# A change to a kernel

A Trainium2 kernel in raw Bass. Each change is traced through the code before it is run; then its result is given, and at the end why.

## The inputs

From the reference program:

~~~python
kernel_name = 'mk_gnn_resnorm_d4_gnn_r8_0bc39b'
~~~

The reference program's inputs, by name, type and shape:

~~~text
x: float32 [12500, 128]
src: int32 [200000]
dst: int32 [200000]
edge_type_4: int32 [200000]
edge_weight: float32 [200000]
edge_weight1: float32 [200000, 1]
L0_gnn_W: float32 [128, 128]
L0_gnn_b: float32 [128]
L1_gnn_W_res: float32 [128, 128]
L1_gnn_W_msg: float32 [257, 128]
L1_gnn_b_msg: float32 [128]
L1_gnn_W_upd: float32 [256, 128]
L1_gnn_b_upd: float32 [128]
L2_gnn_Wq: float32 [128, 128]
L2_gnn_bq: float32 [128]
L2_gnn_Wk: float32 [128, 128]
L2_gnn_bk: float32 [128]
L2_gnn_Wv: float32 [128, 128]
L2_gnn_bv: float32 [128]
L2_gnn_Wr: float32 [128, 128]
L2_gnn_br: float32 [128]
L3_gnn_weight: float32 [5, 128, 128]
L3_gnn_bias: float32 [5, 128]
~~~

## The kernel

This version passes the check below. Parts that the changes do not touch are left out, as marked.

~~~python
from contextlib import ExitStack
import concourse.bass as bass
import numpy as np
from concourse import mybir
F32, BF16, I32, U32 = mybir.dt.float32, mybir.dt.bfloat16, mybir.dt.int32, mybir.dt.uint32
ALU, ACT, AX = mybir.AluOpType, mybir.ActivationFunctionType, mybir.AxisListType
P = 128
D = 128
N, E = 12500, 200000
QUAD = 4
QE = QUAD * P
TILES = 16
QUADS = TILES // QUAD
GE = TILES * P
GROUPS = -(-E // GE)
EP = GROUPS * GE
NT = EP // P
NB = -(-N // P)
NP = NB * P
STEP = 7
STEPS = NB // STEP
# ... lines 22 to 28 stand in the diff
def made(n):
    return n + 1
def free(n):
    return n - 1
def landed(k, dmas):
    return 16 * dmas * (k + 1)
def landed_before(k, dmas):
    return 16 * dmas * k
def any_yet(count):
    return not isinstance(count, int) or count > 0
# ... lines 39 to 71 left out
        for stage, lead in stages:
# ... lines 73 to 88 left out
        for stage, lag in stages:
# ... lines 90 to 103 left out
def pool_wait(pool, sem, value):
    pool.wait_ge(sem, value)
    pool.nop(nofuse=True)
class Memory:
# ... lines 108 to 110 left out
    def sb(self, name, shape, dt=F32):
        return self.ctx.enter_context(self.nc.sbuf_tensor(f"{self.phase}_{name}", shape, dt))
    def ps(self, name, shape):
        return self.ctx.enter_context(self.nc.psum_tensor(f"{self.phase}_{name}_psum", shape, F32))
    def sem(self, name):
        self.sems.append(self.nc.alloc_semaphore(name=f"{self.phase}_{name}"))
        return self.sems[-1]
# ... lines 118 to 123 left out
def edge_row(v, after, row, edge, part, part2):
# ... lines 125 to 128 left out
    after(v.tensor_tensor(row, part, part2, ALU.bitwise_or))
def by_step(flat, n):
    return flat.rearrange("(b p) f -> p b f", p=P)[:, bass.ds(n * STEP, STEP), :]
def row_to_all(row, n):
    return row[0:1, bass.ds(n * GE, GE)].broadcast_to([P, GE])
def prologue(nc, a, t, keep):
    with ExitStack() as ctx:
        m = Memory(nc, ctx, "pro")
        cur, prev, src = m.sb("cur", [GROUPS, GE], I32), m.sb("prev", [GROUPS, GE], I32), m.sb("src", [GROUPS, GE], I32)
        place, inside = m.sb("place", [GROUPS, GE]), m.sb("inside", [GROUPS, GE])
        same, far, seed = m.sb("same", [GROUPS, GE], BF16), m.sb("far", [GROUPS, GE], BF16), m.sb("seed", [GROUPS, GE], BF16)
# ... lines 140 to 146 stand in the diff
        tile_ix = m.sb("tileix", [P, FB], U32)
        stage = m.sb("stage", [P, 2, FSTEP], U32)
        rows = m.sb("rows", [P, 2, FSTEP, P], I32)
        junk2 = m.sb("junk2", [P, P])
        rs_next = m.sb("rsnext", [P, NB])
        edge, part, part2 = (m.sb(x, [P, NB], I32) for x in ("edge", "part", "part2"))
        zero = m.sb("zero", [P, TILES * D])
# ... lines 154 to 159 stand in the diff
        block = ctx.enter_context(nc.Block())
        ROWS_READY = 3
# ... lines 162 to 170 stand in the diff
            sp.dma_start(inside[:, :], a["inside"]).then_inc(edges_in, 16)
            sp.dma_start(src[:, :], a["src_flat"].rearrange("(g e) -> g e", e=GE)).then_inc(more_in, 16)
            sp.dma_start(typ[:, :], a["typ_pt"]).then_inc(more_in, 16)
            sp.dma_start(keep.src_ix[:, :], a["src_pt"].bitcast(U32)).then_inc(more_in, 16)
            sp.wait_ge(rows_ready, ROWS_READY)
            sp.dma_start(t["same"].rearrange("o (g e) -> (o g) e", e=GE), same[:, :]).then_inc(stored, 16)
            sp.dma_start(t["far"].rearrange("o (g e) -> (o g) e", e=GE), far[:, :]).then_inc(stored, 16)
            sp.dma_start(t["seed"].rearrange("o (g e) -> (o g) e", e=GE), seed[:, :]).then_inc(stored, 16)
            sp.dma_start(t["digits"].rearrange("d (g e) -> g d e", e=GE), digits[:, :, :]).then_inc(stored, 16)
            sp.wait_ge(counted, 1)
            with nc.allow_non_contiguous_dma("a node's number per partition"):
                sp.dma_start(t["rs"][0:FB * P].rearrange("(b p) -> p b", p=P), rs[:, :]).then_inc(rs_out, 16)
                sp.wait_ge(rs_out, 16)
                sp.dma_start(rs_next[:, :], t["rs"][1:1 + NP].rearrange("(b p) -> p b", p=P)).then_inc(rs_in, 16)
            sp.wait_ge(stored, 16 * 4)
# ... lines 186 to 199 stand in the diff
                pool_wait(pool, staged, made(n))
                for c in range(FSTEP):
                    pool.indirect_dma_start(out=rows[:, h, c, :], out_offset=None, in_=a["dst_tiles"][:, :], in_offset=bass.IndirectOffsetOnAxis(ap=stage[:, h, c:c + 1], axis=0)).then_inc(rows_in[h], 16)
            skewed(pool, FB // FSTEP, gather, lambda n, h, k: None)
        @block.vector
        def _(v):
            steps = 0
            def after(ins):
                nonlocal steps
                ins.then_inc(dve, 1)
# ... lines 210 to 215 stand in the diff
            after(v.tensor_scalar(starts[:, :], same[:, :], -1.0, 1.0, ALU.mult, ALU.add))
            after(v.tensor_tensor(starts[:, :], starts[:, :], place[:, :], ALU.mult))
            v.tensor_tensor_scan(seed[:, :], inside[:, :], starts[:, :], 0.0, ALU.mult, ALU.max).then_inc(rows_ready, 1)
            v.wait_ge(more_in, 16 * 3)
            after(v.tensor_scalar(digit[:, :], src[:, :], 7, None, ALU.logical_shift_right))
            after(v.tensor_copy(digits[:, 0, :], digit[:, :]))
# ... lines 222 to 236 stand in the diff
                for c in range(FSTEP):
                    counted_one = v.tensor_scalar(junk2[:, :], rows[:, h, c, :], nid[:, bass.ds(n * FSTEP + c, 1)], 0.0, ALU.is_lt, ALU.add, accum_out=within[:, bass.ds(n * FSTEP + c, 1)])
                    counted_one.then_inc(within_made, 1)
                    v.wait_ge(within_made, FSTEP * n + c + 1)
            skewed(v, FB // FSTEP, to_stage, count)
            v.scalar_tensor_tensor(rs[:, :], tile_of[:, :], float(P), within[:, :], ALU.mult, ALU.add).then_inc(counted, 1)
            v.wait_ge(rs_in, 16)
            v.wait_ge(counted, 1)
            after(v.tensor_tensor(keep.has[:, :], rs_next[:, :], rs[:, 0:NB], ALU.is_gt))
            after(v.tensor_scalar(edge[:, :], rs_next[:, :], -1.0, 0.0, ALU.add, ALU.max))
# ... lines 247 to 253 left out
def seed_tiles(nc, t, keep, phase):
    with ExitStack() as ctx:
        m = Memory(nc, ctx, phase)
        rows = m.sb("rows", [GROUPS, TILES, D])
        gathered, stored = m.sem("gathered"), m.sem("stored")
        block = ctx.enter_context(nc.Block())
        firsts = t["seeds"][0:EP, :].rearrange("(g p t) f -> g p t f", p=P, t=TILES)[:, 0, :, :]
        @block.gpsimd
        def _(pool):
            for c in range(TILES):
                pool.indirect_dma_start(out=rows[:, c, :], out_offset=None, in_=t["nodes"][:, :], in_offset=bass.IndirectOffsetOnAxis(ap=keep.first_ix[:, c:c + 1], axis=0)).then_inc(gathered, 16)
        @block.sync
        def _(sp):
            sp.wait_ge(gathered, 16 * TILES)
            sp.dma_start(firsts, rows[:, :, :]).then_inc(stored, 16)
            sp.wait_ge(stored, 16)
def node_phase(nc, a, t, keep, layer, out):
    ins = [["x"], ["x", "acc0", "acc1", "acc2", "acc3"], ["own", "upd"], ["own"], ["own"]][layer]
    cat = [D, 4 * D, 4 * D, 5 * D, 0][layer]
    own = [None, 2 * D, 3 * D, 4 * D, None][layer]
# ... lines 274 to 281 left out
    if layer in (2, 3, 4):
        ins = [f"own{layer - 1}" if x == "own" else x for x in ins]
    outs = [(f"own{layer}" if x == "own" else x, c, w) for x, c, w in outs]
    with ExitStack() as ctx:
        m = Memory(nc, ctx, f"node{layer}")
        xin = [m.sb(f"in_{x}", [P, 2, STEP, D]) for x in ins]
        xh = m.sb("xh", [P, 2, STEP, D])
        last_ix, seed_ix = m.sb("last_ix", [P, 2, STEP], U32), m.sb("seed_ix", [P, 2, STEP], U32)
        if got:
            res = m.sb("res", [P, 2, STEP, got])
            resT = m.sb("resT", [P, STEP * P])
        if norm:
            stats, mv = m.sb("stats", [P, STEP, 6]), m.sb("mv", [P, STEP, 2])
            dev, inv = m.sb("dev", [P, STEP]), m.sb("inv", [P, STEP])
# ... lines 296 to 301 stand in the diff
            w, bias = m.sb("w", [P, cat]), m.sb("bias", [P, cat])
            xT = m.sb("xT", [P, 2, STEP * P])
            res_out = m.sb("out", [P, 2, STEP, cat])
            mm_ps = [m.ps(f"mm{i}", [P, 1024 if cat > 512 else 512]) for i in range(2)]
        tr_ps = m.ps("tr", [P, 1024])
        weights_in = m.sem("weights_in")
        in_landed = [m.sem("in_landed0"), m.sem("in_landed1")]
        res_landed = [m.sem("res_landed0"), m.sem("res_landed1")]
        out_landed = [m.sem("out_landed0"), m.sem("out_landed1")]
        seeds_landed = [m.sem("seeds_landed0"), m.sem("seeds_landed1")]
        last_ix_made, seed_ix_made = m.sem("last_ix_made"), m.sem("seed_ix_made")
        xh_made, tr_made, xT_made = (m.sem(x) for x in ("xh_made", "tr_made", "xT_made"))
        mm_made, mm_used, dev_made, mv_made, dve = (m.sem(x) for x in ("mm_made", "mm_used", "dev_made", "mv_made", "dve"))
        pre_made, preT_made, upd_made, res_masked = (m.sem(x) for x in ("pre_made", "preT_made", "upd_made", "res_masked"))
        block = ctx.enter_context(nc.Block())
        n_out = len(outs) if outs else 1
        n_weights = (2 if cat else 0) + (layer == 2)
        @block.sync
        def _(sp):
            if cat:
                sp.dma_start(w[:, :], a[f"w{layer}"]).then_inc(weights_in, 16)
                sp.dma_start(bias[:, :], a[f"b{layer}"].rearrange("(o c) -> o c", o=1).broadcast_to([P, cat])).then_inc(weights_in, 16)
            if layer == 2:
                sp.dma_start(wupd[:, :], a["w_upd"]).then_inc(weights_in, 16)
            def load(n, h, k):
                if any_yet(free(n)):
                    sp.wait_ge(xh_made, free(n))
                for x, to in zip(ins, xin):
                    sp.dma_start(to[:, h, :, :], by_step(t[x], n)).then_inc(in_landed[h], 16)
            def store(n, h, k):
                if cat:
                    sp.wait_ge(mm_used, STEP * (n + 1))
                    for x, c, wd in outs:
                        sp.dma_start(by_step(t[x], n), res_out[:, h, :, c:c + wd]).then_inc(out_landed[h], 16)
# ... lines 336 to 342 left out
        def _(pool):
            table = {2: "sum1", 3: "sum2", 4: "max3"}.get(layer)
            def gather(n, h, k):
                pool_wait(pool, last_ix_made, made(n))
                if any_yet(free(n)):
                    pool_wait(pool, pre_made if layer == 2 else xh_made, free(n))
                for b in range(STEP):
                    pool.indirect_dma_start(out=res[:, h, b, :], out_offset=None, in_=t[table][:, :], in_offset=bass.IndirectOffsetOnAxis(ap=last_ix[:, h, b:b + 1], axis=0)).then_inc(res_landed[h], 16)
            def scatter(n, h, k):
                pool_wait(pool, seed_ix_made, made(n))
                pool_wait(pool, mm_used, STEP * (n + 1))
                for b in range(STEP):
                    pool.indirect_dma_start(out=t["seeds"][:, :], out_offset=bass.IndirectOffsetOnAxis(ap=seed_ix[:, h, b:b + 1], axis=0), in_=res_out[:, h, b, seeded:seeded + D], in_offset=None).then_inc(seeds_landed[h], 16)
            if got or seeded is not None:
                stepped(pool, ([(gather, 3)] if got else []) + ([(scatter, 0)] if seeded is not None else []))
            if seeded is not None:
                for h in range(2):
                    pool_wait(pool, seeds_landed[h], landed(STEPS // 2 - 1, STEP))
        @block.tensor
        def _(pe):
            if n_weights:
                pe.wait_ge(weights_in, 16 * n_weights)
            def update(n, h, k):
                pe.wait_ge(res_masked, made(n))
                if any_yet(free(n)):
                    pe.wait_ge(xT_made, free(n))
                for b in range(STEP):
                    mm = pe.transpose(tr_ps[:, b * P:(b + 1) * P], res[:, h, b, :], keep.ident[:, :])
                mm.then_inc(pre_made, 1)
                pe.wait_ge(preT_made, made(n))
                if any_yet(free(n)):
                    pe.wait_ge(xh_made, free(n))
                for b in range(STEP):
                    mm = pe.matmul(upd_ps[h][:, b * P:(b + 1) * P], resT[:, b * P:(b + 1) * P], wupd[:, :], start=True, stop=True)
                mm.then_inc(upd_made, 1)
            def turn(n, h, k):
                pe.wait_ge(xh_made, made(n))
                if any_yet(made(n - 1)):
                    pe.wait_ge(xT_made, made(n - 1))
                for b in range(STEP):
                    mm = pe.transpose(tr_ps[:, b * P:(b + 1) * P], xh[:, h, b, :], keep.ident[:, :])
                mm.then_inc(tr_made, 1)
            def multiply(n, h, k):
                pe.wait_ge(xT_made, made(n))
                for b in range(STEP):
                    if any_yet(STEP * n + b - 1):
                        pe.wait_ge(mm_used, STEP * n + b - 1)
                    slot = mm_ps[(h * STEP + b) % 2]
                    rows = xT[:, h, b * P:(b + 1) * P]
                    mm = pe.matmul(slot[:, 0:min(cat, 512)], rows, w[:, 0:min(cat, 512)], start=True, stop=own is None or own >= 512)
                    if own is not None and own < 512:
                        mm = pe.matmul(slot[:, own:own + D], rows, keep.ident[:, :], start=False, stop=True)
                    if cat > 512:
                        pe.matmul(slot[:, 512:cat], rows, w[:, 512:cat], start=True, stop=False)
                        mm = pe.matmul(slot[:, own:own + D], rows, keep.ident[:, :], start=False, stop=True)
                    mm.then_inc(mm_made, 1)
            if cat:
                stepped(pe, [(multiply, 0)] + ([(update, 2)] if layer == 2 else []) + [(turn, 1)])
        @block.scalar
        def _(act):
            def last_indices(n, h, k):
                if any_yet(landed_before(k, STEP)):
                    act.wait_ge(res_landed[h], landed_before(k, STEP))
                act.copy(last_ix[:, h, :], keep.last_ix[:, bass.ds(n * STEP, STEP)]).then_inc(last_ix_made, 1)
            def seed_indices(n, h, k):
                if any_yet(landed_before(k, STEP)):
                    act.wait_ge(seeds_landed[h], landed_before(k, STEP))
                act.copy(seed_ix[:, h, :], keep.seed_ix[:, bass.ds(n * STEP, STEP)]).then_inc(seed_ix_made, 1)
# ... lines 411 to 414 left out
                act.copy(resT[:, :], tr_ps[:, 0:STEP * P]).then_inc(preT_made, 1)
            def root_and_copy(n, h, k):
                if norm:
                    act.wait_ge(mv_made, made(n))
                    act.activation(dev[:, :], mv[:, :, 1], ACT.Sqrt, bias=keep.eps[:, :]).then_inc(dev_made, 1)
                if cat:
                    act.wait_ge(tr_made, made(n))
# ... lines 422 to 431 stand in the diff
            done = 0
            def after(ins, n):
                nonlocal done
                ins.then_inc(dve, 1)
                done += 1
                v.wait_ge(dve, chain * n + done)
            def mask(n, h, k):
                v.wait_ge(res_landed[h], landed(k, STEP))
                return v.tensor_tensor(res[:, h, :, :], res[:, h, :, :], has_of(n).broadcast_to([P, STEP, D]), ALU.mult)
# ... lines 441 to 444 left out
            def normalise(n, h, k):
# ... lines 446 to 487 left out
                else:
                    if any_yet(landed_before(k, n_out)):
                        v.wait_ge(out_landed[h], landed_before(k, n_out))
# ... lines 491 to 494 left out
            def add_bias(n, h, k):
                if any_yet(landed_before(k, n_out)):
                    v.wait_ge(out_landed[h], landed_before(k, n_out))
                if seeded is not None:
                    if any_yet(landed_before(k, STEP)):
                        v.wait_ge(seeds_landed[h], landed_before(k, STEP))
                for b in range(STEP):
                    v.wait_ge(mm_made, STEP * n + b + 1)
                    v.tensor_tensor(res_out[:, h, b, :], mm_ps[(h * STEP + b) % 2][:, 0:cat], bias[:, :], ALU.add).then_inc(mm_used, 1)
# ... lines 504 to 507 left out
def edges_sum0(nc, a, t, keep):
    with ExitStack() as ctx:
        m = Memory(nc, ctx, "edge0")
        seeds, seed = m.sb("seeds", [P, 2, TILES, D]), m.sb("seed", [P, 2, GE], BF16)
# ... lines 512 to 520 left out
        consts_in, place_value_made = m.sem("consts_in"), m.sem("place_value_made")
        edges_in = [m.sem(f"edges_in{h}") for h in range(2)]
        spread_made, src_made, equal_made, masked_made, dup_made, row_made, weighted_made, sum_made, sums_made, ix_made, ix_step = (
            m.sem(x) for x in ("spread_made", "src_made", "equal_made", "masked_made", "dup_made", "row_made", "weighted_made", "sum_made",
                               "sums_made", "ix_made", "ix_step"))
        added = [m.sem(f"added{k}") for k in range(ACCS)]
        block = ctx.enter_context(nc.Block())
# ... lines 528 to 531 left out
        def _(sp):
            for to, of in ((lower, a["lower"]), (trash, a["trash"]), (place_value_in, a["place_value"])):
                sp.dma_start(to[:, :], of).then_inc(consts_in, 16)
            def load(n, h, k):
                if any_yet(QUADS * free(n)):
                    sp.wait_ge(weighted_made, QUADS * free(n))
                sp.dma_start(seed[:, h, :], row_to_all(t["seed"], n)).then_inc(edges_in[h], 16)
                sp.dma_start(digits[:, h, :], t["digits"][:, bass.ds(n * GE, GE)]).then_inc(edges_in[h], 16)
                sp.dma_start(w[:, h, :], a["w_pt"][:, bass.ds(n * TILES, TILES)]).then_inc(edges_in[h], 16)
            def load_seeds(n, h, k, j):
                if any_yet(QUADS * (n - 2) + j + 1):
                    sp.wait_ge(row_made, QUADS * (n - 2) + j + 1)
                sp.dma_start(seeds[:, h, j * QUAD:(j + 1) * QUAD, :].rearrange("p t f -> p (t f)"), by_group(t["seeds"][0:EP, :], n)[:, j * QUAD * D:(j + 1) * QUAD * D]).then_inc(edges_in[h], 16)
            pipelined(sp, [(load_seeds, 0), (at_group(load), 0)])
        @block.gpsimd
        def _(pool):
            def add(n, h, k, j):
                if j == 0:
                    pool_wait(pool, ix_made, made(n))
                pool_wait(pool, sums_made, QUADS * n + j + 1)
                for c in range(QUAD):
                    e = j * QUAD + c
                    if any_yet(16 * (PER_ACC * n + e // ACCS)):
                        pool_wait(pool, added[e % ACCS], 16 * (PER_ACC * n + e // ACCS))
                    pool.indirect_dma_start(out=t[f"acc{e % ACCS}"][:, :], out_offset=bass.IndirectOffsetOnAxis(ap=ix[:, h, e:e + 1], axis=0), in_=sums[:, h, e, :], in_offset=None, compute_op=ALU.add).then_inc(added[e % ACCS], 16)
            pipelined(pool, [(add, 0)])
            for k in range(ACCS):
                pool_wait(pool, added[k], 16 * PER_ACC * GROUPS)
        @block.tensor
        def _(pe):
            pe.wait_ge(place_value_made, 1)
            def spread_quad(n, h, k, j):
# ... lines 564 to 572 left out
                for c in range(QUAD):
                    e = j * QUAD + c
                    mm = pe.matmul(row_ps[j % 2][:, c * D:(c + 1) * D], spread[:, h, e * P:(e + 1) * P], seeds[:, h, e, :], start=True, stop=True)
                mm.then_inc(row_made, 1)
            def sum_quad(n, h, k, j):
# ... lines 578 to 582 left out
                for c in range(QUAD):
                    mm = pe.matmul(sum_ps[j % 2][:, c * D:(c + 1) * D], equal[:, j % 2, c, :], weighted[:, j % 2, c, :], start=True, stop=True)
# ... lines 585 to 587 left out
        def _(act):
# ... lines 589 to 607 left out
        def _(v):
# ... lines 609 to 616 left out
            def compare(n, h, k, j):
# ... lines 618 to 622 left out
                own = srcf[:, h, j * QUAD:(j + 1) * QUAD].unsqueeze(2).broadcast_to([P, QUAD, P])
# ... lines 624 to 649 left out
        self.rows = m.sb("rows", [P, 2, TILES, width])
        self.out = m.sb("out", [P, 2, TILES, out_width])
        self.ix_made = m.sem("ix_made")
        self.edges_in, self.stored = ([m.sem(f"{x}{h}") for h in range(2)] for x in ("edges_in", "stored"))
        self.rows_in = [[m.sem(f"rows_in{h}_{j}") for j in range(QUADS)] for h in range(2)]
# ... lines 655 to 672 left out
def edges_sum1(nc, a, t, keep):
    with ExitStack() as ctx:
        m = Memory(nc, ctx, "edge1")
        g = Gathered(m, D, D, 4)
        seeds, seed, same = m.sb("seeds", [P, 2, TILES, D]), m.sb("seed", [P, 2, GE], BF16), m.sb("same", [P, 2, GE], BF16)
# ... lines 678 to 681 left out
        consts_in = m.sem("consts_in")
        spread_made, pre_made, msg_made, run_made, turned, out_made, zeroed = (m.sem(x) for x in ("spread_made", "pre_made", "msg_made", "run_made", "turned", "out_made", "zeroed"))
        block = ctx.enter_context(nc.Block())
        @block.sync
        def _(sp):
            sp.dma_start(w_dist[:, :], a["w_dist"]).then_inc(consts_in, 16)
            def load(n, h, k):
                if any_yet(QUADS * free(n)):
                    sp.wait_ge(run_made, QUADS * free(n))
                sp.dma_start(seed[:, h, :], row_to_all(t["seed"], n)).then_inc(g.edges_in[h], 16)
                sp.dma_start(seeds[:, h, :, :].rearrange("p t f -> p (t f)"), by_group(t["seeds"][0:EP, :], n)).then_inc(g.edges_in[h], 16)
                sp.dma_start(same[:, h, :], row_to_all(t["same"], n)).then_inc(g.edges_in[h], 16)
                sp.dma_start(dist[:, h, :], a["ed_row"][:, bass.ds(n * GE, GE)]).then_inc(g.edges_in[h], 16)
            def store(n, h, k):
                sp.wait_ge(out_made, QUADS * made(n))
                sp.dma_start(by_group(t["sum1"], n), g.out[:, h, :, :].rearrange("p t f -> p (t f)")).then_inc(g.stored[h], 16)
            two_ahead(sp, GROUPS, load, store)
            for h in range(2):
                sp.wait_ge(g.stored[h], landed(GROUPS // 2 - 1, 1))
        @block.gpsimd
        def _(pool):
            g.gather(pool, t["a1"], pre_made)
        @block.tensor
        def _(pe):
            pe.wait_ge(consts_in, 16)
            def sum_quad(n, h, k, j):
# ... lines 708 to 711 left out
                ps = msg_ps[j % 2]
# ... lines 713 to 719 left out
                for c in range(QUAD):
                    mm = pe.matmul(ps[:, c * P:(c + 1) * P], g.rows[:, h, j * QUAD + c, :], keep.ident[:, :], start=False, stop=c == QUAD - 1)
                mm.then_inc(pre_made, 1)
            def turn_quad(n, h, k, j):
# ... lines 724 to 727 left out
                for c in range(QUAD):
                    mm = pe.transpose(turn_ps[j % 2][:, c * P:(c + 1) * P], run[:, j % 2, c * P:(c + 1) * P], keep.ident[:, :])
# ... lines 730 to 732 left out
        def _(act):
            def relu(n, h, k, j):
                q = QUADS * n + j
                act.wait_ge(pre_made, made(q))
                if any_yet(free(q)):
                    act.wait_ge(run_made, free(q))
                act.activation(msg[:, j % 2, :], msg_ps[j % 2][:, :], ACT.Relu).then_inc(msg_made, 1)
                g.next_indices(act, keep.src_ix, n, h, k, j)
            def copy_out(n, h, k, j):
                if j == 0 and any_yet(landed_before(k, 1)):
                    act.wait_ge(g.stored[h], landed_before(k, 1))
                act.wait_ge(turned, made(QUADS * n + j))
                act.copy(g.out[:, h, j * QUAD:(j + 1) * QUAD, :], turn_ps[j % 2][:, :].rearrange("p (c f) -> p c f", f=D)).then_inc(out_made, 1)
            g.first_indices(act, keep.src_ix)
            pipelined(act, [(relu, 0), (copy_out, 1)])
        @block.vector
        def _(v):
            v.memset(run[:, 1, QE - 1:QE], 0.0).then_inc(zeroed, 1)
            v.wait_ge(zeroed, 1)
            def spread_group(n, h, k):
                v.wait_ge(g.edges_in[h], landed(k, g.edge_dmas))
                if any_yet(QUADS * free(n)):
                    v.wait_ge(pre_made, QUADS * free(n))
                v.tensor_scalar(spread[:, h, :], seed[:, h, :], keep.iota[:, 0:1], None, ALU.is_equal).then_inc(spread_made, 1)
            def scan(n, h, k, j):
                q = QUADS * n + j
                v.wait_ge(msg_made, made(q))
                if any_yet(free(q)):
                    v.wait_ge(turned, free(q))
                if any_yet(q):
                    v.wait_ge(run_made, q)
                v.tensor_tensor_scan(run[:, j % 2, :], same[:, h, j * QE:(j + 1) * QE], msg[:, j % 2, :], run[:, (j - 1) % 2, QE - 1:QE], ALU.mult, ALU.add).then_inc(run_made, 1)
            pipelined(v, [(at_group(spread_group), -1), (scan, 0)])
def edges_max3(nc, a, t, keep):
    with ExitStack() as ctx:
# ... lines 768 to 771 left out
        turned_in, run_made, turned, out_made, zeroed = (m.sem(x) for x in ("turned_in", "run_made", "turned", "out_made", "zeroed"))
        block = ctx.enter_context(nc.Block())
        @block.sync
        def _(sp):
            def load(n, h, k):
                if any_yet(QUADS * free(n)):
                    sp.wait_ge(run_made, QUADS * free(n))
                sp.nop(nofuse=True)
                sp.dma_start(far[:, h, :], row_to_all(t["far"], n)).then_inc(g.edges_in[h], 16)
            def store(n, h, k):
                sp.wait_ge(out_made, QUADS * made(n))
                sp.dma_start(by_group(t["max3"], n), g.out[:, h, :, :].rearrange("p t f -> p (t f)")).then_inc(g.stored[h], 16)
            two_ahead(sp, GROUPS, load, store)
            for h in range(2):
                sp.wait_ge(g.stored[h], landed(GROUPS // 2 - 1, 1))
        @block.gpsimd
        def _(pool):
            g.gather(pool, t["rel"], turned_in)
        @block.tensor
        def _(pe):
            def turn_in(n, h, k, j):
# ... lines 793 to 796 left out
                for c in range(QUAD):
                    mm = pe.transpose(in_ps[j % 2][:, c * P:(c + 1) * P], g.rows[:, h, j * QUAD + c, :], keep.ident[:, :])
                mm.then_inc(turned_in, 1)
            def turn_out(n, h, k, j):
# ... lines 801 to 804 left out
                for c in range(QUAD):
                    mm = pe.transpose(turn_ps[j % 2][:, c * P:(c + 1) * P], run[:, j % 2, c * P:(c + 1) * P], keep.ident[:, :])
# ... lines 807 to 809 left out
        def _(act):
            def copy_out(n, h, k, j):
                if j == 0 and any_yet(landed_before(k, 1)):
                    act.wait_ge(g.stored[h], landed_before(k, 1))
                act.wait_ge(turned, made(QUADS * n + j))
                act.copy(g.out[:, h, j * QUAD:(j + 1) * QUAD, :], turn_ps[j % 2][:, :].rearrange("p (c f) -> p c f", f=D)).then_inc(out_made, 1)
                g.next_indices(act, keep.rel_ix, n, h, k, j)
            g.first_indices(act, keep.rel_ix)
            pipelined(act, [(copy_out, 0)])
        @block.vector
        def _(v):
            v.memset(run[:, 1, QE - 1:QE], 0.0).then_inc(zeroed, 1)
            v.wait_ge(zeroed, 1)
            def scan(n, h, k, j):
                q = QUADS * n + j
                if j == 0:
                    v.wait_ge(g.edges_in[h], landed(k, 1))
                v.wait_ge(turned_in, made(q))
                if any_yet(free(q)):
                    v.wait_ge(turned, free(q))
                if any_yet(q):
                    v.wait_ge(run_made, q)
                v.tensor_tensor_scan(run[:, j % 2, :], far[:, h, j * QE:(j + 1) * QE], in_ps[j % 2][:, :], run[:, (j - 1) % 2, QE - 1:QE], ALU.add, ALU.max).then_inc(run_made, 1)
            pipelined(v, [(scan, 0)])
def edges_attend2(nc, a, t, keep):
    with ExitStack() as ctx:
        m = Memory(nc, ctx, "edge2")
        g = Gathered(m, 2 * D, TW, 3)
        seeds, seed, far = m.sb("seeds", [P, 2, TILES, D]), m.sb("seed", [P, 2, GE], BF16), m.sb("far", [P, 2, GE], BF16)
# ... lines 839 to 845 left out
        consts_in, zeroed = m.sem("consts_in"), m.sem("zeroed")
# ... lines 847 to 851 left out
        block = ctx.enter_context(nc.Block())
        @block.sync
        def _(sp):
            sp.dma_start(heads[:, :], a["heads"]).then_inc(consts_in, 16)
            sp.dma_start(negident[:, :], a["negident"]).then_inc(consts_in, 16)
            def load(n, h, k):
                if any_yet(QUADS * free(n)):
                    sp.wait_ge(fall_made, QUADS * free(n))
                sp.dma_start(seed[:, h, :], row_to_all(t["seed"], n)).then_inc(g.edges_in[h], 16)
                sp.dma_start(seeds[:, h, :, :].rearrange("p t f -> p (t f)"), by_group(t["seeds"][0:EP, :], n)).then_inc(g.edges_in[h], 16)
                sp.dma_start(far[:, h, :], row_to_all(t["far"], n)).then_inc(g.edges_in[h], 16)
            def store(n, h, k):
                sp.wait_ge(num_out, QUADS * made(n))
                sp.wait_ge(den_out, QUADS * made(n))
                sp.dma_start(by_group(t["sum2"], n), g.out[:, h, :, :].rearrange("p t f -> p (t f)")).then_inc(g.stored[h], 16)
            two_ahead(sp, GROUPS, load, store)
            for h in range(2):
                sp.wait_ge(g.stored[h], landed(GROUPS // 2 - 1, 1))
        @block.gpsimd
        def _(pool):
            g.gather(pool, t["kv"], v_turned)
        @block.tensor
        def _(pe):
            pe.wait_ge(consts_in, 16 * 2)
            def queries_keys(n, h, k, j):
# ... lines 877 to 882 left out
                for c in range(QUAD):
                    e = j * QUAD + c
                    mm = pe.matmul(q_ps[:, c * P:(c + 1) * P], seeds[:, h, e, :], spread[:, h, e * P:(e + 1) * P], start=True, stop=True)
# ... lines 886 to 889 left out
                for c in range(QUAD):
                    mm = pe.transpose(k_ps[:, c * P:(c + 1) * P], g.rows[:, h, j * QUAD + c, 0:D], keep.ident[:, :])
# ... lines 892 to 898 left out
            def values(n, h, k, j):
# ... lines 900 to 902 left out
                for c in range(QUAD):
                    mm = pe.transpose(v_ps[:, c * P:(c + 1) * P], g.rows[:, h, j * QUAD + c, D:2 * D], keep.ident[:, :])
# ... lines 905 to 909 left out
            def turn_out(n, h, k, j):
# ... lines 911 to 914 left out
                for c in range(QUAD):
                    mm = pe.transpose(num_ps[:, c * P:(c + 1) * P], num[:, j % 2, c * P:(c + 1) * P], keep.ident[:, :])
# ... lines 917 to 920 left out
                for c in range(QUAD):
                    mm = pe.transpose(den_ps[:, c * P:(c + 1) * P], den[:, j % 2, c * P:(c + 1) * P], keep.ident[:, :])
# ... lines 923 to 925 left out
        def _(act):
# ... lines 927 to 967 left out
        def _(v):
            v.memset(top[:, 1, QE:QE + 1], 0.0).then_inc(zeroed, 1)
            v.memset(num[:, 1, QE - 1:QE], 0.0).then_inc(zeroed, 1)
            v.memset(den[:, 1, QE - 1:QE], 0.0).then_inc(zeroed, 1)
            v.wait_ge(zeroed, 3)
            v.memset(one[:, :], 1.0).then_inc(one_made, 1)
            def products(n, h, k, j):
# ... lines 975 to 979 left out
                v.tensor_tensor(prod[:, j % 2, :], k_ps[:, :], q_sb[:, j % 2, :], ALU.mult).then_inc(prod_made, 1)
            def maxima(n, h, k, j):
# ... lines 982 to 988 left out
                v.tensor_tensor_scan(top[:, j % 2, 1:QE + 1], far[:, h, j * QE:(j + 1) * QE], s_ps[j % 2][:, :], top[:, (j - 1) % 2, QE:QE + 1], ALU.add, ALU.max).then_inc(top_made, 1)
            def falls(n, h, k, j):
# ... lines 991 to 995 left out
                v.tensor_tensor(fall[:, j % 2, :], top[:, j % 2, 0:QE], top[:, j % 2, 1:QE + 1], ALU.subtract).then_inc(diff_made, 1)
            def forget(n, h, k, j):
                q = QUADS * n + j
                v.wait_ge(diff_made, made(q))
                v.tensor_tensor(fall[:, j % 2, :], fall[:, j % 2, :], far[:, h, j * QE:(j + 1) * QE], ALU.add).then_inc(fall_made, 1)
            def weigh(n, h, k, j):
# ... lines 1002 to 1006 left out
                v.tensor_tensor(val[:, j % 2, :], v_ps[:, :], ex[:, j % 2, :], ALU.mult).then_inc(val_made, 1)
            def sums(n, h, k, j):
# ... lines 1009 to 1014 left out
                v.tensor_tensor_scan(den[:, j % 2, :], fade[:, j % 2, :], ex[:, j % 2, :], den[:, (j - 1) % 2, QE - 1:QE], ALU.mult, ALU.add).then_inc(den_made, 1)
                v.wait_ge(val_made, made(q))
                v.tensor_tensor_scan(num[:, j % 2, :], fade[:, j % 2, :], val[:, j % 2, :], num[:, (j - 1) % 2, QE - 1:QE], ALU.mult, ALU.add).then_inc(num_made, 1)
# ... lines 1018 to 1040 left out
        keep, m = Keep(), Memory(nc, ctx, "keep")
        keep.ident, keep.iota, keep.eps = m.sb("ident", [P, P]), m.sb("iota", [P, 1]), m.sb("eps", [P, 1])
        keep.has, keep.last_ix, keep.seed_ix = m.sb("has", [P, NB]), m.sb("lastix", [P, NB], U32), m.sb("seedix", [P, NB], U32)
        keep.first_ix = m.sb("firstix", [GROUPS, TILES], U32)
        keep.src_ix, keep.rel_ix = m.sb("srcix", [P, NT], U32), m.sb("relix", [P, NT], U32)
# ... lines 1046 to 1053 left out
        seed_tiles(nc, t, keep, "tiles2")
        edges_attend2(nc, a, t, keep)
        node_phase(nc, a, t, keep, 3, out)
        edges_max3(nc, a, t, keep)
        node_phase(nc, a, t, keep, 4, out)
def constants():
    p, e = np.arange(P), np.arange(GE) % P
    node = lambda blocks: (np.arange(blocks)[None, :] * P + p[:, None]).astype(np.float32)
# ... lines 1062 to 1067 stand in the diff
        "inside": np.broadcast_to(e > 0, (GROUPS, GE)).astype(np.float32),
        "nid": node(FB),
        "spare": node(NB) + EP,
        "lower": np.tri(P, P, -1, dtype=np.float32),
        "trash": (NP + p[:, None]).astype(np.float32),
        "place_value": np.repeat([[float(P)], [1.0]], P, 1).astype(np.float32),
        "heads": (np.kron(np.eye(HEADS), np.ones((HC, HC))) / np.sqrt(HC)).astype(np.float32),
    }
def laid_out(i):
    def filled(x, rows, value):
        x = np.asarray(x)
        return np.concatenate([x, np.full((rows - len(x), *x.shape[1:]), value, x.dtype)])
    def by_partition(x):
        return np.ascontiguousarray(x.reshape(NT, P).T)
    g = {k: np.asarray(v) for k, v in i.items()}
    src, dst = filled(g["src"], EP, N), filled(g["dst"], EP, NP - 1)
    zero = np.zeros(D, np.float32)
    msg, upd = g["L1_gnn_W_msg"], g["L1_gnn_W_upd"]
    rel_w, rel_b = g["L3_gnn_weight"], g["L3_gnn_bias"]
    return {
        "x": filled(g["x"], NP, 0),
# ... lines 1089 to 1094 stand in the diff
        "w0": np.ascontiguousarray(g["L0_gnn_W"].T), "b0": g["L0_gnn_b"],
        "w1": np.concatenate([msg[:D], msg[D:2 * D], g["L1_gnn_W_res"], upd[:D]], 1),
        "b1": np.concatenate([zero, g["L1_gnn_b_msg"], zero, g["L1_gnn_b_upd"]]),
        "w_dist": msg[2 * D:], "w_upd": upd[D:],
        "w2": np.concatenate([g[f"L2_gnn_W{x}"] for x in "kvqr"], 1),
        "b2": np.concatenate([g[f"L2_gnn_b{x}"] for x in "kvqr"]),
        "w3": np.concatenate(list(rel_w), 1), "b3": rel_b.reshape(-1),
    }
# ... lines 1103 to 1112 left out
~~~

## The check

Each version is built for the chip and then run in the instruction-level simulator with its race detector on. The run must end, and the outputs must be finite and agree with the reference within bounds. A version can fail by a data race, a semaphore race, a deadlock, NaN or inf, wrong values, a read of memory that it has not written, or a refusal by the build. The simulator fills memory that was never written with NaN and refuses most reads of bytes that still belong to an earlier tile.

## Change 1, to the kernel above

~~~diff
--- before.py
+++ after.py
@@ -22,7 +22,10 @@
 FB, FSTEP = 100, 10
 HEADS, HC = 4, 32
 RELS = 4
+CHUNKS = -(-NT // P)
+ZEROS_AHEAD = 3
 ACCS = 4
+ACC_ROWS = (NP + P) // P
 TW = D + HEADS
 FAR = 3.0e38
 EPS = 1e-5
@@ -140,7 +143,12 @@
         starts, digit = m.sb("starts", [GROUPS, GE]), m.sb("digit", [GROUPS, GE], I32)
         digits = m.sb("digits", [GROUPS, 2, GE], BF16)
         typ = m.sb("typ", [P, NT], I32)
-        firsti, first, junk = m.sb("firsti", [P, NT], I32), m.sb("first", [P, NT]), m.sb("junk", [P, NT])
+        first, low, high = (m.sb(x, [P, CHUNKS], I32) for x in ("first", "low", "high"))
+        lowf, highf = m.sb("lowf", [P, CHUNKS]), m.sb("highf", [P, CHUNKS])
+        low_hot, high_hot = m.sb("low_hot", [P, CHUNKS, P]), m.sb("high_hot", [P, CHUNKS, FB])
+        place_row, upper, ones = m.sb("place_row", [P, P]), m.sb("upper", [P, P]), m.sb("ones", [P, P])
+        hist, smaller = m.sb("hist", [P, FB]), m.sb("smaller", [P, FB])
+        hist_ps, within_ps, total_ps = m.ps("hist", [P, FB]), m.ps("smaller", [P, FB]), m.ps("total", [P, FB])
         nid = m.sb("nid", [P, FB])
         spare = m.sb("spare", [P, NB])
         before, tile_of, within, rs = (m.sb(x, [P, FB]) for x in ("before", "tileof", "within", "rs"))
@@ -154,6 +162,7 @@
         consts_in, edges_in, more_in = m.sem("consts_in"), m.sem("edges_in"), m.sem("more_in")
         dve, zeroed, stored, rs_out, rs_in = m.sem("dve"), m.sem("zeroed"), m.sem("stored"), m.sem("rs_out"), m.sem("rs_in")
         within_made = m.sem("within_made")
+        hot_made, hist_made, hist_copied, smaller_made = m.sem("hot_made"), m.sem("hist_made"), m.sem("hist_copied"), m.sem("smaller_made")
         zero_made, staged, counted = m.sem("zero_made"), m.sem("staged"), m.sem("counted")
         rows_in = [m.sem("rows_in0"), m.sem("rows_in1")]
         rows_ready = m.sem("rows_ready")
@@ -162,9 +171,8 @@
         seeds = t["seeds"]
         @block.sync
         def _(sp):
-            for to, of in ((nid, a["nid"]), (spare, a["spare"]), (keep.ident, a["ident"]), (keep.iota, a["iota"]), (keep.eps, a["eps"]), (keep.first_ix, a["dst_first"].rearrange("(g t) -> g t", t=TILES).bitcast(U32))):
+            for to, of in ((nid, a["nid"]), (spare, a["spare"]), (keep.ident, a["ident"]), (keep.iota, a["iota"]), (keep.eps, a["eps"]), (first, a["first_pt"]), (place_row, a["place_row"]), (upper, a["upper"]), (keep.first_ix, a["dst_first"].rearrange("(g t) -> g t", t=TILES).bitcast(U32))):
                 sp.dma_start(to[:, :], of).then_inc(consts_in, 16)
-            sp.dma_start(firsti[:, :], a["dst_first"].rearrange("(o t) -> o t", o=1).broadcast_to([P, NT])).then_inc(consts_in, 16)
             sp.dma_start(cur[:, :], a["dst_prev"][1:1 + EP].rearrange("(g e) -> g e", e=GE)).then_inc(edges_in, 16)
             sp.dma_start(prev[:, :], a["dst_prev"][0:EP].rearrange("(g e) -> g e", e=GE)).then_inc(edges_in, 16)
             sp.dma_start(place[:, :], a["place"]).then_inc(edges_in, 16)
@@ -186,14 +194,24 @@
         @block.scalar
         def _(act):
             act.wait_ge(zero_made, 1)
-            with act.Fori(0, GROUPS) as g:
-                nc.scalar.dma_start(seeds[bass.ds(g * GE, GE), :].rearrange("(p t) f -> p (t f)", p=P), zero[:, :]).then_inc(zeroed, 16)
-            for k in range(ACCS):
-                rows_k = (NP + P) // P
-                for lo in range(0, rows_k, TILES):
-                    w = min(TILES, rows_k - lo)
-                    act.dma_start(t[f"acc{k}"].rearrange("(p t) f -> p (t f)", p=P)[:, lo * D:(lo + w) * D], zero[:, 0:w * D]).then_inc(zeroed, 16)
-            act.wait_ge(zeroed, 16 * (GROUPS + ACCS * -(-((NP + P) // P) // TILES)))
+            def clear(g):
+                if any_yet(g - ZEROS_AHEAD):
+                    act.wait_ge(zeroed, 16 * (g - ZEROS_AHEAD))
+                act.dma_start(seeds[bass.ds(g * GE, GE), :].rearrange("(p t) f -> p (t f)", p=P), zero[:, :]).then_inc(zeroed, 16)
+            for g in range(ZEROS_AHEAD + 1):
+                clear(g)
+            with act.Fori(ZEROS_AHEAD + 1, GROUPS) as g:
+                clear(g)
+            act.wait_ge(zeroed, 16 * GROUPS)
+        @block.tensor
+        def _(pe):
+            pe.wait_ge(hot_made, 1)
+            for c in range(CHUNKS):
+                mm = pe.matmul(hist_ps[:, :], low_hot[:, c, :], high_hot[:, c, :], start=c == 0, stop=c == CHUNKS - 1)
+            mm.then_inc(hist_made, 1)
+            pe.wait_ge(hist_copied, 1)
+            pe.matmul(within_ps[:, :], upper[:, :], hist[:, :], start=True, stop=True)
+            pe.matmul(total_ps[:, :], ones[:, :], hist[:, :], start=True, stop=True).then_inc(smaller_made, 1)
         @block.gpsimd
         def _(pool):
             def gather(n, h, k):
@@ -210,6 +228,26 @@
                 steps += 1
                 v.wait_ge(dve, steps)
             v.memset(zero[:, :], 0.0).then_inc(zero_made, 1)
+            after(v.memset(ones[:, :], 1.0))
+            v.wait_ge(consts_in, 16 * 9)
+            after(v.tensor_scalar(low[:, :], first[:, :], P - 1, None, ALU.bitwise_and))
+            after(v.tensor_scalar(high[:, :], first[:, :], 7, None, ALU.logical_shift_right))
+            after(v.tensor_copy(lowf[:, :], low[:, :]))
+            after(v.tensor_copy(highf[:, :], high[:, :]))
+            for c in range(CHUNKS):
+                v.tensor_scalar(low_hot[:, c, :], place_row[:, :], lowf[:, c:c + 1], None, ALU.is_equal)
+                hot = v.tensor_scalar(high_hot[:, c, :], place_row[:, 0:FB], highf[:, c:c + 1], None, ALU.is_equal)
+            hot.then_inc(hot_made, 1)
+            v.wait_ge(hist_made, 1)
+            v.tensor_copy(hist[:, :], hist_ps[:, :]).then_inc(hist_copied, 1)
+            v.wait_ge(smaller_made, 1)
+            after(v.tensor_tensor_scan(smaller[:, :], ones[:, 0:FB], total_ps[:, :], 0.0, ALU.mult, ALU.add))
+            after(v.tensor_tensor(smaller[:, :], smaller[:, :], total_ps[:, :], ALU.subtract))
+            after(v.tensor_tensor(before[:, :], smaller[:, :], within_ps[:, :], ALU.add))
+            after(v.tensor_scalar(tile_of[:, :], before[:, :], -1.0, 0.0, ALU.add, ALU.max))
+            after(v.tensor_copy(tile_ix[:, :], tile_of[:, :]))
+            for h in range(2):
+                v.tensor_copy(stage[:, h, :], tile_ix[:, h * FSTEP:(h + 1) * FSTEP]).then_inc(staged, 1)
             v.wait_ge(edges_in, 16 * 4)
             after(v.tensor_tensor(same[:, :], cur[:, :], prev[:, :], ALU.is_equal))
             v.tensor_scalar(far[:, :], same[:, :], -1.0, FAR, ALU.add, ALU.mult).then_inc(rows_ready, 1)
@@ -222,15 +260,10 @@
             after(v.tensor_scalar(digit[:, :], src[:, :], P - 1, None, ALU.bitwise_and))
             v.tensor_copy(digits[:, 1, :], digit[:, :]).then_inc(rows_ready, 1)
             v.scalar_tensor_tensor(keep.rel_ix[:, :], typ[:, :], float(NP), keep.src_ix[:, :], ALU.mult, ALU.add)
-            v.wait_ge(consts_in, 16 * 7)
-            after(v.tensor_copy(first[:, :], firsti[:, :]))
-            for b in range(FB):
-                after(v.tensor_scalar(junk[:, :], first[:, :], nid[:, b:b + 1], 0.0, ALU.is_lt, ALU.add, accum_out=before[:, b:b + 1]))
-            after(v.tensor_scalar(tile_of[:, :], before[:, :], -1.0, 0.0, ALU.add, ALU.max))
-            after(v.tensor_copy(tile_ix[:, :], tile_of[:, :]))
             def to_stage(n, h, k):
-                if any_yet(landed_before(k, FSTEP)):
-                    v.wait_ge(rows_in[h], landed_before(k, FSTEP))
+                if isinstance(n, int) and n < 2:
+                    return
+                v.wait_ge(rows_in[h], landed_before(k, FSTEP))
                 v.tensor_copy(stage[:, h, :], tile_ix[:, bass.ds(n * FSTEP, FSTEP)]).then_inc(staged, 1)
             def count(n, h, k):
                 v.wait_ge(rows_in[h], landed(k, FSTEP))
@@ -296,6 +329,8 @@
         if layer == 2:
             wupd = m.sb("wupd", [P, D])
             upd_ps = [m.ps(f"upd{i}", [P, 1024]) for i in range(2)]
+        if layer == 0:
+            zero, zero_made, zeroed = m.sb("zero", [P, TILES * D]), m.sem("zero_made"), m.sem("zeroed")
         if layer == 3:
             den = m.sb("den", [P, STEP, HEADS])
         if cat:
@@ -422,10 +457,20 @@
                     if any_yet(STEP * free(n)):
                         act.wait_ge(mm_made, STEP * free(n))
                     act.copy(xT[:, h, :], tr_ps[:, 0:STEP * P]).then_inc(xT_made, 1)
+            if layer == 0:
+                act.wait_ge(zero_made, 1)
+                for k in range(ACCS):
+                    for lo in range(0, ACC_ROWS, TILES):
+                        wd = min(TILES, ACC_ROWS - lo)
+                        act.dma_start(t[f"acc{k}"].rearrange("(p t) f -> p (t f)", p=P)[:, lo * D:(lo + wd) * D], zero[:, 0:wd * D]).then_inc(zeroed, 16)
             stepped(act, ([(last_indices, 3)] if got else []) + ([(copy_sums, 2)] if layer == 2 else []) + [(root_and_copy, 1)]
                     + ([(seed_indices, 0)] if seeded is not None else []))
+            if layer == 0:
+                act.wait_ge(zeroed, 16 * ACCS * -(-ACC_ROWS // TILES))
         @block.vector
         def _(v):
+            if layer == 0:
+                v.memset(zero[:, :], 0.0).then_inc(zero_made, 1)
             if cat:
                 v.wait_ge(weights_in, 16 * n_weights)
             chain = {0: 0, 1: 6, 2: 4, 3: 7, 4: 4}[layer]
@@ -1062,6 +1107,7 @@
     return {
         "ident": np.eye(P, dtype=np.float32),
         "negident": -np.eye(P, dtype=np.float32),
+        "place_row": np.broadcast_to(p, (P, P)).astype(np.float32), "upper": np.tri(P, P, -1, dtype=np.float32).T,
         "iota": p[:, None].astype(np.float32),
         "eps": np.full((P, 1), EPS, np.float32),
         "place": np.broadcast_to(e, (GROUPS, GE)).astype(np.float32),
@@ -1089,6 +1135,7 @@
         "src_flat": src, "src_pt": by_partition(src),
         "dst_prev": np.concatenate([np.array([-1], dst.dtype), dst]),
         "dst_tiles": dst.reshape(NT, P), "dst_first": np.ascontiguousarray(dst[::P]),
+        "first_pt": filled(dst[::P], CHUNKS * P, FB * P).reshape(CHUNKS, P).T,
         "typ_pt": by_partition(filled(g["edge_type_4"], EP, 0)),
         "w_pt": by_partition(filled(g["edge_weight"], EP, 0)),
         "ed_row": filled(g["edge_weight1"], EP, 0).reshape(1, EP),
~~~

### Trace

1. The diff, hunk by hunk.
 - Constants: `CHUNKS = -(-NT // P)`, `ZEROS_AHEAD = 3`, `ACC_ROWS`.
 - Prologue buffers: `firsti`, `junk` and the wide `first` go. A small `first`, `low`, `high`, `lowf`, `highf`, two one-hot buffers, `place_row`, `upper`, `ones`, `hist`, `smaller` and three PSUM tensors come.
 - Semaphores `hot_made`, `hist_made`, `hist_copied`, `smaller_made`.
 - Sync loads: three more on `consts_in`, the broadcast one removed.
 - Scalar: the seeds clearing is throttled on `zeroed`; the acc clearing leaves. A tensor block is added.
 - Vector: histogram in place of the `FB` compare loop; `stage` prefilled; `to_stage` skips n = 0 and 1.
 - Node phase 0: `zero`, `zero_made`, `zeroed`, and the acc clearing.
 - Host arrays `place_row`, `upper`, `first_pt`.

2. Numbers. GROUPS = ceil(200000/2048) = 98, EP = 200704, NT = 1568, CHUNKS = ceil(12.25) = 13, NB = 98, NP = 12544, ACC_ROWS = 12672/128 = 99.

3. Space. Three [128, 1568] 4-byte buffers leave, 18816 bytes per partition. In come 6656 + 5200 for the one-hots, 1536 for three [P, P], 800 for `hist` and `smaller`, and 260 for the five small ones: 14452. The prologue shrinks. Node phase 0 gains 8192 bytes beside working buffers of about 7 KiB each, so growth is small.

4. Constants. The loop now loads nid, spare, ident, iota, eps, first, place_row, upper and first_ix: 9 DMAs. `v.wait_ge(consts_in, 16 * 9)` needs all of them, so no partial count arises. `nid`, read later by `count`, is covered by this earlier wait. PE reads `upper` only after `hot_made`, which follows that Vector wait, and `ones` is waited through `after`. Every new input has a writer before its first read.

5. Does the histogram give the old count? `first` holds 1568 tile heads and 96 fillers of 12800. A filler has low 0 and high 100, outside the 0..99 compared, so it drops out. A padded head is at most 12543, high 97. `hist[l, b]` counts heads with low l and high b. `upper` is `np.tri(P, P, -1).T`, 1 where l < p, so `within_ps[p, b]` counts heads of block b below p. `total_ps` is the column sum on every partition. The scan gives an inclusive prefix, the subtraction makes it exclusive, and the addition yields heads below 128·b + p. This is the old `before`. Counts are exact in fp32.

6. Operands. `first_pt` is 1664 elements reshaped to (13, 128) and transposed: [128, 13], the shape of `first`. It and `upper` are transposed numpy views, where `w0` is made contiguous; how the harness copies arrays is not printed, so nothing rests on it. Matmul: K = 128, M = 128, N = 100, fp32 into PSUM. Each Vector instruction has at most one PSUM input: the scan reads `ones` and `total_ps`, the next two read `smaller` and one PSUM tensor. The masks and shift use the int32 form that `digit` uses. All legal.

7. PSUM. Each tensor is 400 bytes and fits in one 2 KiB bank. Could a bank conflict occur? PE writes `hist_ps`, Vector copies it after `hist_made`, PE resumes after `hist_copied`, and Vector reads again after `smaller_made`. The engines alternate strictly. If `total_ps` and `within_ps` shared a bank, the `start=True` of `total_ps` would clear bits of `within_ps`, but the Trainium skill's PSUM page says only bits are cleared, data stays, and neither group accumulates further.

8. One-hots: 26 Vector writes, and only the last has `.then_inc(hot_made, 1)`. The skill's tensor page gives the Vector queue as strict FIFO. No Vector instruction reads those bytes; PE does, after the last completes. A completion order for Vector is not stated in so many words, so a small doubt remains.

9. Staging. The prefill increments `staged` to 1 and 2 after the waited `tile_ix`. Gathers 0 and 1 want 1 and 2. `to_stage(2)` waits `rows_in[0]` ≥ 160, all ten gathers of n = 0, before rewriting `stage[:, 0, :]`, and makes `staged` 3. For n = 9, k = 4: 640. This needs `skewed` to peel n = 0 and 1 as Python integers; its lines are left out.

10. Node phase 0. The memset makes `zero_made` 1, then 4 × 7 DMAs of at most 16 rows (last one 99 − 96 = 3). The final wait is 16·4·7 = 448, the total. `acc` is next touched by `edges_sum0`, a later phase as far as the names show. No mid-way wait on this `zeroed` exists, so this semaphore closes.

11. Prologue clearing. `act.wait_ge(zeroed, 16 * (g - ZEROS_AHEAD))` precedes the DMA of g, and all DMAs add 16 to one semaphore. Trips 0 to 3: g − 3 is at most 0, no wait, four DMAs issued. g = 4: waits for 16 with DMAs 0, 1, 2, 3 outstanding, 64 increments possible. g = 50: waits for 752 with 50 issued, 800 possible. g = 97: waits for 1504 with 97 issued, 1552 possible. The end wait is 16·98 = 1568, the total.

12. Which increments meet the wait at g = 4? Could the queue order fix it as DMA 0? The skill's DMA page says completion is not FIFO per issuing engine, and that with two DMAs in flight on one semaphore early engine completions of a later one fill the count. So 16 can be formed from parts of DMAs 0 to 3 or from another one whole. The wait is met by different increments.

13. Does it harm data? `zero` is never rewritten, the `seeds` ranges are disjoint, and the last wait covers everything. So values survive; the wait is only a throttle. It is not a hang either: at every trip enough increments are already issued. The wait itself is nevertheless ambiguous, the form a semaphore check rejects whatever the data does. The removed version had a single wait for the total, and the printed waits on the parity-split semaphores (`rows_in[h]`, `out_landed[h]`, `added[k]`) are for all that was issued.

14. Weighing. The histogram, the PSUM banks, constants, prefill and moved acc clearing close on printed lines, apart from `skewed`. The one fault found is the throttle on `zeroed`, present from g = 4 on every schedule. The doubt is whether the detector orders DMAs of one queue among themselves. The forecast is a semaphore race on `zeroed` in the prologue.

Verdict before the run: it fails with a semaphore race (chance of passing: 37 in 100).

### Result

The version failed with a semaphore race.

~~~text
SemaphoreRace: Activation (I-12855) waits for semaphore $104 pro_zeroed >= 16, which can be met by Activation (I-81) (incremented it to 16) and also by Activation (I-84) (incremented it to 64): on hardware the wait may pass after either.
~~~

## Trying a fix

Steps 11 to 13 found this fault. `pro_zeroed >= 16` is the wait at g = 4: I-81 brings the count to 16 and I-84 to 64, with four clearing DMAs on one semaphore. A repair must give each DMA in flight its own semaphore and keep the depth of `ZEROS_AHEAD`.

~~~diff
--- before.py
+++ after.py
@@ -161,5 +161,6 @@
         zero = m.sb("zero", [P, TILES * D])
         consts_in, edges_in, more_in = m.sem("consts_in"), m.sem("edges_in"), m.sem("more_in")
-        dve, zeroed, stored, rs_out, rs_in = m.sem("dve"), m.sem("zeroed"), m.sem("stored"), m.sem("rs_out"), m.sem("rs_in")
+        dve, stored, rs_out, rs_in = m.sem("dve"), m.sem("stored"), m.sem("rs_out"), m.sem("rs_in")
+        zeroed = [m.sem(f"zeroed{s}") for s in range(ZEROS_AHEAD + 1)]
         within_made = m.sem("within_made")
         hot_made, hist_made, hist_copied, smaller_made = m.sem("hot_made"), m.sem("hist_made"), m.sem("hist_copied"), m.sem("smaller_made")
@@ -195,13 +196,18 @@
         def _(act):
             act.wait_ge(zero_made, 1)
-            def clear(g):
-                if any_yet(g - ZEROS_AHEAD):
-                    act.wait_ge(zeroed, 16 * (g - ZEROS_AHEAD))
-                act.dma_start(seeds[bass.ds(g * GE, GE), :].rearrange("(p t) f -> p (t f)", p=P), zero[:, :]).then_inc(zeroed, 16)
-            for g in range(ZEROS_AHEAD + 1):
-                clear(g)
-            with act.Fori(ZEROS_AHEAD + 1, GROUPS) as g:
-                clear(g)
-            act.wait_ge(zeroed, 16 * GROUPS)
+            slots = len(zeroed)
+            def clear(k, s):
+                if any_yet(k):
+                    act.wait_ge(zeroed[s], 16 * k)
+                act.dma_start(seeds[bass.ds((k * slots + s) * GE, GE), :].rearrange("(p t) f -> p (t f)", p=P), zero[:, :]).then_inc(zeroed[s], 16)
+            for s in range(slots):
+                clear(0, s)
+            with act.Fori(1, GROUPS // slots) as k:
+                for s in range(slots):
+                    clear(k, s)
+            for s in range(GROUPS % slots):
+                clear(GROUPS // slots, s)
+            for s in range(slots):
+                act.wait_ge(zeroed[s], 16 * len(range(s, GROUPS, slots)))
         @block.tensor
         def _(pe):
~~~

Before each DMA, its slot's wait asks for 16·k, exactly everything issued on that semaphore, so no later DMA can fill the count. The 98 groups make 24 full rounds and two more; the last waits are 400, 400, 384 and 384. At most four DMAs stay in flight. New risks are three more semaphores and the register expression for the range. The larger risk is a hidden second fault: the one-hot writes signalled only by the last, or the staging. Chance of passing: 80 in 100.

The patched version passed the check.

The pass confirms that the race on `zeroed` is gone. The patch cures it: each of the four semaphores has at most one clearing DMA in flight, and the change's depth and loop stay. The text before the run says that a repair must give each DMA its own semaphore, which is too strong: a single wait for the total would also end the race, but would drop the throttle. It gives up nothing of the change and costs three more semaphores. The one-hots and the staging, which the forecast doubted, passed unedited in the same run. The patched version was not run on a chip. No other printed place shows this slip.

## Why change 1 failed

A wait for a count is sound when each increment that it does not count is ordered after the wait or after the increments that it counted. Here neither holds. The Trainium skill's DMA page says that completion is not FIFO per issuing engine. Before the change, one wait for everything issued protected these lines. By the code, a chip would lose no data, only the strictness of the throttle.

The trace in hindsight. The forecast was right, and by the true cause: steps 11 and 12 decided it. Step 13 misnames `added[k]` as split by parity, where the code splits it four ways by `e % ACCS`; its judgement that the data survives holds in the code. Step 14's doubt, whether the detector orders DMAs of one queue among themselves, is settled for these clearing DMAs: it does not order their increments on `zeroed`. Step 8 left a doubt on the 26 one-hot writes behind a single increment, and step 9 rested on the left-out lines of `skewed`. The patched version touches neither and passed, so the check found no fault in them; that says nothing about a chip. The trace named no second fault, and none showed.

To carry over. When DMA issue is throttled by waiting on a shared completion semaphore for less than all that was issued on it, count the increments possible at that wait: if they exceed the value, the wait names no particular DMA, unless the extra increments are ordered after the ones that the wait counts. One semaphore per in-flight slot keeps each wait at the full issued total.
